# A change to a kernel

A Trainium2 kernel in raw Bass. Each change is traced through the code before it is run; then its result is given, and at the end why.

## The inputs

From the reference program:

~~~python
kernel_name = 'mk_macaron_d1_jaxref_r8_3f96a9'
~~~

The reference program's inputs, by name, type and shape:

~~~text
L0_attn_x: float32 [2, 1024, 128]
L0_attn_W_in: float32 [128, 128]
L0_attn_W_k: float32 [256, 128]
L0_attn_W_v: float32 [256, 128]
L0_attn_W_q: float32 [256, 128]
L0_attn_W_beta: float32 [256, 128]
L0_attn_b_beta: float32 [8, 32]
L0_attn_W_out: float32 [128, 256]
L0_ffn_centroids: float32 [64, 128]
L0_ffn_expert_biases: float32 [64]
L0_ffn_Ws_up: float32 [128, 64]
L0_ffn_Ws_down: float32 [64, 128]
L0_ffn_W_up: float32 [64, 128, 64]
L0_ffn_W_down: float32 [64, 64, 128]
~~~

## The kernel

This version passes the check below.

~~~python
from contextlib import ExitStack
import concourse.bass as bass
from concourse import mybir
F32 = mybir.dt.float32
ALU = mybir.AluOpType
ACT = mybir.ActivationFunctionType
AX = mybir.AxisListType
P = 128
D = 128
HEADS, N = 8, 32
M = HEADS * N
E, F = 64, 64
EC = E * F // P
B, T = 2, 1024
STEPS = 64
TILES = T // STEPS
G = 4
GRP = 16
NGRP = STEPS // GRP
RING = 32
HALF = STEPS // 2
W1 = N + 1
LN_EPS, NORM_EPS, SUM_EPS = 1e-5, 1e-6, 1e-8
CH = EC + 1
GD, GT, GA = 13, 3, 3
PD, PP, PT, PA = 9, 2, 3, 7
BCAST = 0
def macaron_program(nc, x, w_in, w_k, w_v, w_q, w_beta, b_beta, w_out, cent, ebias, ws_up, ws_down, w_up, w_down,
                    out, key_rows, query_rows):
    with ExitStack() as ctx:
        def sb(name, shape):
            return ctx.enter_context(nc.sbuf_tensor(name, shape, F32))
        def ps(name):
            return ctx.enter_context(nc.psum_tensor(name, [P, 512], F32))
        def sem(name):
            return ctx.enter_context(nc.semaphore(name))
        WU = sb("WU", [P, EC, 2, F])
        WD = sb("WD", [P, EC, D])
        WSU = sb("WSU", [P, F])
        WSD = sb("WSD", [F, D])
        CENT = sb("CENT", [P, E])
        EB = sb("EB", [P, E])
        WIN = sb("WIN", [P, D])
        WK = sb("WK", [P, M])
        WQ = sb("WQ", [P, M])
        WV = sb("WV", [P, M])
        WB = sb("WB", [P, M])
        WO = sb("WO", [P, 2, D])
        BB = sb("BB", [P, 2])
        IDENT = sb("IDENT", [P, P])
        SEL = sb("SEL", [E, E, F])
        POW = sb("POW", [P, 16])
        XA = sb("XA", [P, D])
        X1N = sb("X1N", [P, D])
        X1P = sb("X1P", [P, D])
        X2 = sb("X2", [P, D])
        OT = sb("OT", [P, D])
        XT = sb("XT", [P, 2, P])
        CT = sb("CT", [E, 2, P])
        HS = sb("HS", [P, 2, 2, P])
        HG = sb("HG", [P, 2, 2, P])
        HSH = sb("HSH", [F, 2, P])
        st = [sb(f"st{u}", [P, 6]) for u in range(3)]
        mv = [sb(f"mv{u}", [P, 2]) for u in range(3)]
        ve = [sb(f"ve{u}", [P, 1]) for u in range(3)]
        rstd = [sb(f"rstd{u}", [P, 1]) for u in range(3)]
        xn = [sb(f"xn{u}", [P, D]) for u in range(3)]
        biased = [sb(f"biased{u}", [P, E]) for u in range(2)]
        top8 = [sb(f"top8{u}", [P, 8]) for u in range(2)]
        rest = [sb(f"rest{u}", [P, E]) for u in range(2)]
        chosen = [sb(f"chosen{u}", [P, E]) for u in range(2)]
        th_aff = [sb(f"th_aff{u}", [P, E]) for u in range(2)]
        w2 = [sb(f"w2{u}", [P, E]) for u in range(2)]
        wsum = [sb(f"wsum{u}", [P, 3]) for u in range(2)]
        cw = [sb(f"cw{u}", [P, P]) for u in range(2)]
        XNT = sb("XNT", [P, P])
        XP = sb("XP", [P, P])
        KSQ = sb("KSQ", [P, M])
        KSS = sb("KSS", [P, 4, HEADS])
        KT = sb("KT", [P, HEADS, W1])
        QT = sb("QT", [P, M])
        VN = sb("VN", [P, 2, B, STEPS])
        BN = sb("BN", [P, 2, B, STEPS])
        BT = sb("BT", [P, 2, B, STEPS])
        KB = sb("KB", [P, STEPS, G, W1])
        QB = sb("QB", [P, STEPS, G, N])
        SR = sb("SR", [P, RING, G, W1])
        PR = sb("PR", [P, G, W1])
        DEL = sb("DEL", [P, G])
        WT = sb("WT", [P, G, N])
        QS = sb("QS", [P, G, N])
        UU = sb("UU", [P, G, N])
        PQ = sb("PQ", [P, STEPS, G, N])
        SQS = sb("SQS", [P, STEPS, G])
        CO = sb("CO", [P, 2, B, STEPS])
        up_ps = [ps("up0"), ps("up1")]
        acc = [ps("acc0"), ps("acc1")]
        cell_ps = ps("cell_ps")
        kq_ps = ps("kq_ps")
        vb_ps = ps("vb_ps")
        gate_ps = [ps("gate_ps"), vb_ps]
        weights_in = sem("weights_in")
        pool_consts, dve_consts = sem("pool_consts"), sem("dve_consts")
        x_in = sem("x_in")
        gd = [sem("gd0"), sem("gd1")]
        gp = [sem("gp0"), sem("gp1")]
        gt = [sem("gt0"), sem("gt1")]
        ga = [sem("ga0"), sem("ga1")]
        up_done, silu_done, gated, down_done = sem("up_done"), sem("silu_done"), sem("gated"), sem("down_done")
        x1_done, out_ready, out_stored = sem("x1_done"), sem("out_ready"), sem("out_stored")
        pd, pp, pt, pa = sem("pd"), sem("pp"), sem("pt"), sem("pa")
        k_stored, q_stored, v_placed, beta_placed = (sem(s) for s in ("k_stored", "q_stored", "v_placed", "beta_placed"))
        kb_in = [sem(f"kb_in{r}") for r in range(NGRP)]
        qb_in = [sem(f"qb_in{r}") for r in range(NGRP)]
        prod_done, delta_done, outer_done, u_done, s_done, bs_done, pq_done = (sem(s) for s in (
            "prod_done", "delta_done", "outer_done", "u_done", "s_done", "bs_done", "pq_done"))
        sq_done, osilu_done, co_done, y_done, x2_done = (sem(s) for s in (
            "sq_done", "osilu_done", "co_done", "y_done", "x2_done"))
        carried = sem("carried")
        def each_iteration(eng, body):
            body(0, (True, False, False))
            body(1, (True, True, False))
            with eng.Fori(2, TILES - 1) as k:
                body(k, (True, True, True))
            body(TILES - 1, (True, True, True))
            body(TILES, (False, True, True))
            body(TILES + 1, (False, False, True))
        def g_of(h):
            return slice(2 * h, 2 * h + 2)
        NW = 15
        block = ctx.enter_context(nc.Block())
        @block.sync
        def _(sp):
            sp.dma_start(XA[0:STEPS, :], x[0, 0:STEPS, :]).then_inc(x_in, 16)
            sp.dma_start(XA[STEPS:P, :], x[1, 0:STEPS, :]).then_inc(x_in, 16)
            for dst, src in ((CENT[:], cent), (EB[:], ebias.partition_broadcast(P)), (WSU[:], ws_up), (WSD[:], ws_down),
                             (WU[:], w_up.rearrange("(c m) d f -> d c m f", m=2)),
                             (WD[:], w_down.rearrange("(c m) f d -> (m f) c d", m=2)),
                             (WIN[:], w_in), (WK[:], w_k), (WQ[:], w_q), (WV[:], w_v), (WB[:], w_beta),
                             (WO[:], w_out.rearrange("(h p) d -> p h d", h=2)),
                             (BB[:], b_beta)):
                sp.dma_start(dst, src).then_inc(weights_in, 16)
            def iteration(k, has):
                if has[0]:
                    for b in range(B):
                        if b == 0:
                            sp.wait_ge(pd, k * PD + 8)
                        dst = key_rows.rearrange("s t (b h) w -> b t h s w", b=B)[b]
                        for h in range(2):
                            sp.dma_start(dst[:, h], KT[b * STEPS:(b + 1) * STEPS, 4 * h:4 * h + 4, :]).then_inc(k_stored, 16)
                    for b in range(B):
                        if b == 0:
                            sp.wait_ge(pa, k * PA + 4)
                        dst = query_rows.rearrange("s t (b h) w -> b t h s w", b=B)[b]
                        for h in range(2):
                            sp.dma_start(dst[:, h], QT[b * STEPS:(b + 1) * STEPS, 128 * h:128 * h + 128].rearrange(
                                "t (s w) -> t s w", s=4)).then_inc(q_stored, 16)
                    sp.wait_ge(x1_done, 2 * k + 2)
                    sp.sem_inc(carried, 1)
                    if not isinstance(k, int) or k + 1 < TILES:
                        for b in range(B):
                            sp.dma_start(XA[b * STEPS:(b + 1) * STEPS, :],
                                         x[b, bass.ds((k + 1) * STEPS, STEPS), :]).then_inc(x_in, 16)
                if has[2]:
                    sp.wait_ge(out_ready, k - 1)
                    sp.sem_inc(carried, 1)
                    for b in range(B):
                        sp.dma_start(out[b, bass.ds((k - 2) * STEPS, STEPS), :],
                                     OT[b * STEPS:(b + 1) * STEPS, :]).then_inc(out_stored, 16)
                if has[0]:
                    sp.wait_ge(k_stored, 64 * (k + 1))
                    sp.wait_ge(q_stored, 64 * (k + 1))
                    for r in range(NGRP):
                        if has[1]:
                            sp.wait_ge(pq_done, (k - 1) * STEPS + GRP * (r + 1))
                        for s in range(4):
                            rows = slice(N * s, N * s + N)
                            steps = slice(GRP * r, GRP * r + GRP)
                            sp.dma_start(KB[rows, steps, :, :].rearrange("p t g w -> p (t g w)"),
                                         key_rows[s, steps].rearrange("t g w -> (t g w)").partition_broadcast(N)).then_inc(kb_in[r], 16)
                            sp.dma_start(QB[rows, steps, :, :].rearrange("p t g w -> p (t g w)"),
                                         query_rows[s, steps].rearrange("t g w -> (t g w)").partition_broadcast(N)).then_inc(qb_in[r], 16)
                    for r in range(NGRP):
                        sp.wait_ge(kb_in[r], 64 * (k + 1))
                        sp.wait_ge(qb_in[r], 64 * (k + 1))
                    sp.sem_inc(carried, 1)
            each_iteration(sp, iteration)
            sp.wait_ge(out_stored, 32 * TILES)
        @block.gpsimd
        def _(pool):
            pool.memset(IDENT[:], 0.0).then_inc(pool_consts, 1)
            pool.memset(POW[:, 0:8], -0.5)
            pool.memset(POW[:, 8:16], 0.5).then_inc(pool_consts, 1)
            pool.wait_ge(pool_consts, 2)
            pool.affine_select(out=IDENT[:], in_=IDENT[:], compare_op=ALU.not_equal, fill=1.0, base=0,
                               pattern=[[-1, P]], channel_multiplier=1).then_inc(pool_consts, 1)
            pool.wait_ge(pool_consts, 3)
            pool.tensor_copy(SEL[:], IDENT[0:E, 0:E].unsqueeze(2).to_broadcast([E, E, F])).then_inc(pool_consts, 1)
            def iteration(k, has):
                for u, j in ((1, k - 2), (0, k)):
                    if has[2 if u else 0]:
                        pool.wait_ge(gd[u], j * GD + 3)
                        pool.tensor_tensor(rstd[u][:], ve[u][:], POW[:, 0:1], ALU.pow).then_inc(gp[u], 1)
                if has[0]:
                    pool.wait_ge(pd, k * PD + 3)
                    pool.tensor_tensor(rstd[2][:], ve[2][:], POW[:, 0:1], ALU.pow).then_inc(pp, 1)
                    pool.wait_ge(pd, k * PD + 5)
                    pool.tensor_tensor(KSS[:, 1, :], KSS[:, 0, :], POW[:, 8:16], ALU.pow).then_inc(pp, 1)
            each_iteration(pool, iteration)
        @block.tensor
        def _(pe):
            pe.wait_ge(weights_in, 16 * 13)
            pe.wait_ge(pool_consts, 4)
            pe.wait_ge(dve_consts, 2)
            def gate_step(u, j, n):
                if n == 1:
                    pe.wait_ge(gd[u], j * GD + 4)
                    pe.transpose(gate_ps[u][:, 0:P], xn[u][:], IDENT[:]).then_inc(gt[u], 1)
                elif n == 2:
                    pe.wait_ge(ga[u], j * GA + 1)
                    pe.matmul(gate_ps[u][:, P:P + E], XT[:, u, :], CENT[:], start=True, stop=True).then_inc(gt[u], 1)
                elif n == 3:
                    pe.wait_ge(gd[u], j * GD + 13)
                    pe.transpose(gate_ps[u][:, 0:P], cw[u][:], IDENT[:]).then_inc(gt[u], 1)
            def up(k, e):
                if e >= 2:
                    pe.wait_ge(silu_done, k * CH + e - 1)
                    pe.wait_ge(gated, k * EC + e - 1)
                if e < EC:
                    pe.matmul(up_ps[e % 2][:, 0:256], WU[:, e, :, :], XT[:, :, :], start=True, stop=True)
                    pe.matmul(up_ps[e % 2][:, 256:512], SEL[:, 2 * e:2 * e + 2, :],
                              CT[:, :, :], start=True, stop=True).then_inc(up_done, 1)
                else:
                    pe.matmul(up_ps[e % 2][0:F, 0:256], WSU[:], XT[:, :, :], start=True, stop=True).then_inc(up_done, 1)
            def down(k, e):
                if e < EC:
                    pe.wait_ge(gated, k * EC + e + 1)
                    for u in range(2):
                        ins = pe.matmul(acc[u][:, 0:D], HG[:, e % 2, u, :], WD[:, e, :], start=(e == 0), stop=False)
                else:
                    pe.wait_ge(silu_done, k * CH + e + 1)
                    for u in range(2):
                        ins = pe.matmul(acc[u][:, 0:D], HSH[:, u, :], WSD[:], start=False, stop=True)
                ins.then_inc(down_done, 1)
            def cell_inputs(k, n):
                if n == 1:
                    pe.wait_ge(pd, k * PD + 4)
                    pe.transpose(cell_ps[:, 384:512], xn[2][:], IDENT[:]).then_inc(pt, 1)
                elif n == 2:
                    pe.wait_ge(pa, k * PA + 1)
                    pe.matmul(gate_ps[0][:, 384:512], WIN[:], XNT[:], start=True, stop=True).then_inc(pt, 1)
                elif n == 3:
                    pe.wait_ge(pa, k * PA + 2)
                    pe.matmul(kq_ps[:, 0:M], XP[:], WK[:], start=True, stop=True)
                    pe.matmul(kq_ps[:, M:2 * M], XP[:], WQ[:], start=True, stop=True)
                    for h in range(2):
                        pe.matmul(vb_ps[:, P * h:P * h + P], WV[:, P * h:P * h + P], XP[:], start=True, stop=True)
                        ins = pe.matmul(vb_ps[:, M + P * h:M + P * h + P], WB[:, P * h:P * h + P], XP[:], start=True, stop=True)
                    ins.then_inc(pt, 1)
            def row_sums(j, half):
                pe.wait_ge(pq_done, j * STEPS + HALF * (half + 1))
                for c in range(N):
                    ins = pe.matmul(cell_ps[:, P * half:P * half + P],
                                    IDENT[:], PQ[:, HALF * half:HALF * half + HALF, :, c],
                                    start=(c == 0), stop=(c == N - 1))
                ins.then_inc(sq_done, 1)
            def cell_output(j):
                pe.wait_ge(co_done, j + 1)
                for h in range(2):
                    ins = pe.matmul(cell_ps[:, 256:384], CO[:, h, :, :], WO[:, h, :],
                                    start=(h == 0), stop=(h == 1))
                ins.then_inc(y_done, 1)
            def iteration(k, has):
                if has[2]:
                    cell_output(k - 2)
                for n in (1, 2, 3):
                    if has[2]:
                        gate_step(1, k - 2, n)
                    if has[0]:
                        gate_step(0, k, n)
                if has[2]:
                    pe.wait_ge(ga[1], (k - 2) * GA + 3)
                if has[0]:
                    pe.wait_ge(ga[0], k * GA + 3)
                up(k, 0)
                up(k, 1)
                for e in range(CH):
                    down(k, e)
                    if e + 2 < CH:
                        up(k, e + 2)
                if has[0]:
                    for n in (1, 2, 3):
                        cell_inputs(k, n)
                if has[1]:
                    row_sums(k - 1, 0)
                    row_sums(k - 1, 1)
            each_iteration(pe, iteration)
        @block.scalar
        def _(act):
            act.preload_act_table_set("silu_and_others")
            act.wait_ge(weights_in, 16 * 13)
            act.wait_ge(dve_consts, 2)
            def gate_step(u, j, n):
                if n == 1:
                    act.wait_ge(gt[u], j * GT + 1)
                    act.copy(XT[:, u, :], gate_ps[u][:, 0:P]).then_inc(ga[u], 1)
                elif n == 2:
                    act.wait_ge(gt[u], j * GT + 2)
                    act.activation(th_aff[u][:], gate_ps[u][:, P:P + E], ACT.Tanh, scale=0.5).then_inc(ga[u], 1)
                elif n == 3:
                    act.wait_ge(gt[u], j * GT + 3)
                    act.copy(CT[:, u, :], gate_ps[u][0:E, 0:P]).then_inc(ga[u], 1)
            def silu(k, e):
                act.wait_ge(up_done, k * CH + e + 1)
                if e < EC:
                    if e >= 2:
                        act.wait_ge(gated, k * EC + e - 1)
                    act.activation(HS[:, e % 2, :, :], up_ps[e % 2][:, 0:256], ACT.Silu).then_inc(silu_done, 1)
                else:
                    act.activation(HSH[:], up_ps[e % 2][0:F, 0:256], ACT.Silu).then_inc(silu_done, 1)
            def cell_inputs(k, n):
                if n == 1:
                    act.wait_ge(pt, k * PT + 1)
                    act.copy(XNT[:], cell_ps[:, 384:512]).then_inc(pa, 1)
                elif n == 2:
                    act.wait_ge(pt, k * PT + 2)
                    act.activation(XP[:], gate_ps[0][:, 384:512], ACT.Silu).then_inc(pa, 1)
                elif n == 3:
                    act.wait_ge(pt, k * PT + 3)
                    act.activation(KSQ[:], kq_ps[:, 0:M], ACT.Square).then_inc(pa, 1)
                elif n == 4:
                    if not isinstance(k, int) or k >= 1:
                        act.wait_ge(q_stored, 64 * k)
                    act.copy(QT[:], kq_ps[:, M:2 * M]).then_inc(pa, 1)
                elif n == 5:
                    if not isinstance(k, int) or k >= 1:
                        act.wait_ge(v_placed, NGRP * k)
                    act.copy(VN[:].rearrange("p h b t -> p (h b t)"), vb_ps[:, 0:M]).then_inc(pa, 1)
                elif n in (6, 7):
                    h = n - 6
                    if n == 6 and (not isinstance(k, int) or k >= 1):
                        act.wait_ge(beta_placed, k)
                    act.activation(BN[:, h, :, :].rearrange("p b t -> p (b t)"), vb_ps[:, M + P * h:M + P * h + P], ACT.Tanh,
                                   bias=HB[:, h:h + 1], scale=0.5).then_inc(pa, 1)
            HB = sb("HB", [P, 2])
            half_bias = sem("half_bias")
            act.mul(HB[:], BB[:], 0.5).then_inc(half_bias, 1)
            act.wait_ge(half_bias, 1)
            def decayed(j, t, h):
                act.wait_ge(s_done, j * 2 * STEPS + 2 * t + h + 1)
                for hh in range(2):
                    g = 2 * h + hh
                    ins = act.activation(QS[:, g, :], SR[:, (t - 1) % RING, g, 0:N], ACT.Identity,
                                         scale=BT[:, hh, h, t:t + 1])
                ins.then_inc(bs_done, 1)
            def new_state(j, t, h):
                act.wait_ge(u_done, j * 2 * STEPS + 2 * t + h + 1)
                act.activation(SR[:, t % RING, g_of(h), 0:N], UU[:, g_of(h), :], ACT.Tanh).then_inc(s_done, 1)
            def iteration(k, has):
                if has[2]:
                    act.wait_ge(sq_done, 2 * (k - 1))
                    act.activation(SQS[:].rearrange("p t g -> p (t g)"), cell_ps[:, 0:256], ACT.Silu).then_inc(osilu_done, 1)
                for n in (1, 2, 3):
                    if has[2]:
                        gate_step(1, k - 2, n)
                    if has[0]:
                        gate_step(0, k, n)
                for e in range(CH):
                    silu(k, e)
                if has[0]:
                    for n in range(1, PA + 1):
                        cell_inputs(k, n)
                if has[1]:
                    act.wait_ge(beta_placed, k)
                    for h in range(2):
                        decayed(k - 1, 0, h)
                    for t in range(STEPS):
                        for h in range(2):
                            new_state(k - 1, t, h)
                            if t + 1 < STEPS:
                                decayed(k - 1, t + 1, h)
            each_iteration(act, iteration)
        @block.vector
        def _(dve):
            dve.memset(SR[:], 0.0).then_inc(dve_consts, 1)
            dve.memset(KT[:, :, N:W1], 0.0)
            dve.memset(XT[:], 0.0)
            for u in range(2):
                dve.memset(cw[u][:, E:P], 0.0)
            dve.memset(CT[:], 0.0).then_inc(dve_consts, 1)
            dve.wait_ge(dve_consts, 1)
            dve.memset(SR[:, :, :, N:W1], 1.0).then_inc(s_done, 2)
            dve.wait_ge(weights_in, 16 * 13)
            def steady():
                dve.sem_inc(carried, 1)
            def normalise(u, src, n, done, per, j):
                if n == 1:
                    dve.bn_stats(st[u][:], src).then_inc(done, 1)
                elif n == 2:
                    dve.wait_ge(done, j * per + 1)
                    steady()
                    dve.bn_aggr(mv[u][:], st[u][:]).then_inc(done, 1)
                elif n == 3:
                    dve.wait_ge(done, j * per + 2)
                    dve.tensor_scalar(ve[u][:], mv[u][:, 1:2], LN_EPS, None, ALU.add).then_inc(done, 1)
                elif n == 4:
                    dve.tensor_scalar(xn[u][:], src, mv[u][:, 0:1], rstd[u][:], ALU.subtract, ALU.mult).then_inc(done, 1)
            def gate_step(u, j, n):
                src, done = (X2 if u else XA)[:], gd[u]
                if n == 1:
                    if u:
                        dve.wait_ge(x2_done, j + 1)
                    else:
                        dve.wait_ge(x_in, 32 * (j + 1))
                if n == 4:
                    dve.wait_ge(gp[u], j + 1)
                if n <= 4:
                    normalise(u, src, n, done, GD, j)
                elif n == 5:
                    dve.wait_ge(ga[u], j * GA + 2)
                    dve.tensor_tensor(biased[u][:], gate_ps[u][:, P:P + E], EB[:], ALU.add).then_inc(done, 1)
                elif n == 6:
                    dve.wait_ge(done, j * GD + 5)
                    steady()
                    dve.max(top8[u][:], biased[u][:]).then_inc(done, 1)
                elif n == 7:
                    dve.wait_ge(done, j * GD + 6)
                    steady()
                    dve.match_replace(rest[u][:], top8[u][:], biased[u][:], -3.0e38).then_inc(done, 1)
                elif n == 8:
                    dve.wait_ge(done, j * GD + 7)
                    dve.tensor_tensor(chosen[u][:], rest[u][:], biased[u][:], ALU.not_equal).then_inc(done, 1)
                elif n == 9:
                    dve.wait_ge(done, j * GD + 8)
                    dve.scalar_tensor_tensor(w2[u][:], th_aff[u][:], 1.0, chosen[u][:], ALU.add, ALU.mult).then_inc(done, 1)
                elif n == 10:
                    dve.wait_ge(done, j * GD + 9)
                    dve.tensor_reduce(wsum[u][:, 0:1], w2[u][:], AX.X, ALU.add).then_inc(done, 1)
                elif n == 11:
                    dve.wait_ge(done, j * GD + 10)
                    dve.tensor_scalar(wsum[u][:, 1:2], wsum[u][:, 0:1], 0.5, SUM_EPS, ALU.mult, ALU.add).then_inc(done, 1)
                elif n == 12:
                    dve.wait_ge(done, j * GD + 11)
                    dve.reciprocal(wsum[u][:, 2:3], wsum[u][:, 1:2]).then_inc(done, 1)
                elif n == 13:
                    dve.wait_ge(done, j * GD + 12)
                    dve.tensor_scalar(cw[u][:, 0:E], w2[u][:], wsum[u][:, 2:3], 0.5, ALU.mult, ALU.mult).then_inc(done, 1)
            def gate(k, e):
                dve.wait_ge(silu_done, k * CH + e + 1)
                if e >= 2:
                    dve.wait_ge(down_done, k * CH + e - 1)
                dve.tensor_tensor(HG[:, e % 2, :, :].rearrange("p u t -> p (u t)"), HS[:, e % 2, :, :].rearrange("p u t -> p (u t)"),
                                  up_ps[e % 2][:, 256:512], ALU.mult).then_inc(gated, 1)
            def ffn_sums(k, has):
                dve.wait_ge(down_done, (k + 1) * CH)
                if has[0]:
                    if not isinstance(k, int) or k >= 1:
                        dve.tensor_copy(X1P[:], X1N[:]).then_inc(x1_done, 1)
                    else:
                        dve.memset(X1P[:], 0.0).then_inc(x1_done, 1)
                    dve.wait_ge(x1_done, 2 * k + 1)
                    dve.scalar_tensor_tensor(X1N[:], acc[0][:, 0:D], 0.5, XA[:], ALU.mult, ALU.add).then_inc(x1_done, 1)
                if has[2]:
                    if not isinstance(k, int) or k > 2:
                        dve.wait_ge(out_stored, 32 * (k - 2))
                    dve.scalar_tensor_tensor(OT[:], acc[1][:, 0:D], 0.5, X2[:], ALU.mult, ALU.add).then_inc(out_ready, 1)
            def cell_inputs(k, n):
                if n == 1:
                    dve.wait_ge(x1_done, 2 * k + 2)
                if n == 4:
                    dve.wait_ge(pp, k * PP + 1)
                if n <= 4:
                    normalise(2, X1N[:], n, pd, PD, k)
                elif n == 5:
                    dve.wait_ge(pa, k * PA + 3)
                    dve.tensor_reduce(KSS[:, 0, :], KSQ[:].rearrange("p (h n) -> p h n", h=HEADS), AX.X, ALU.add).then_inc(pd, 1)
                elif n == 6:
                    dve.wait_ge(pp, k * PP + 2)
                    dve.tensor_scalar(KSS[:, 2, :], KSS[:, 1, :], NORM_EPS, -1.0, ALU.add, ALU.mult).then_inc(pd, 1)
                elif n == 7:
                    dve.wait_ge(pd, k * PD + 6)
                    dve.reciprocal(KSS[:, 3, :], KSS[:, 2, :]).then_inc(pd, 1)
                elif n == 8:
                    if not isinstance(k, int) or k >= 1:
                        dve.wait_ge(k_stored, 64 * k)
                    dve.wait_ge(pa, k * PA + 4)
                    dve.wait_ge(pd, k * PD + 7)
                    dve.tensor_tensor(KT[:, :, 0:N], kq_ps[:, 0:M].rearrange("p (h n) -> p h n", h=HEADS),
                                      KSS[:, 3, :].unsqueeze(2).to_broadcast([P, HEADS, N]), ALU.mult).then_inc(pd, 1)
                elif n == 9:
                    dve.wait_ge(pa, k * PA + 7)
                    dve.tensor_scalar(BN[:], BN[:], 0.5, 0.5, ALU.mult, ALU.add).then_inc(pd, 1)
            def place(k):
                dve.wait_ge(pd, k * PD + 9)
                dve.tensor_copy(BT[:], BN[:]).then_inc(beta_placed, 1)
                for r in range(NGRP):
                    dve.wait_ge(kb_in[r], 64 * (k + 1))
                    for b in range(B):
                        steps = slice(GRP * r, GRP * r + GRP)
                        ins = dve.tensor_copy(KB[:, steps, 2 * b:2 * b + 2, N], VN[:, :, b, steps].rearrange("p h t -> p t h"))
                    ins.then_inc(v_placed, 1)
            def n_of(j, t, h):
                return j * 2 * STEPS + 2 * t + h + 1
            def prod(j, t, h):
                if h == 0 and t % GRP == 0:
                    dve.wait_ge(v_placed, NGRP * j + t // GRP + 1)
                dve.wait_ge(s_done, n_of(j, t, h))
                dve.tensor_tensor(PR[:, g_of(h), :], SR[:, (t - 1) % RING, g_of(h), :], KB[:, t, g_of(h), :],
                                  ALU.mult).then_inc(prod_done, 1)
            def delta(j, t, h):
                dve.wait_ge(prod_done, n_of(j, t, h))
                dve.tensor_reduce(DEL[:, g_of(h)], PR[:, g_of(h), :], AX.X, ALU.add).then_inc(delta_done, 1)
            def outer(j, t, h):
                dve.wait_ge(delta_done, n_of(j, t, h))
                dve.tensor_tensor(WT[:, g_of(h), :], KB[:, t, g_of(h), 0:N],
                                  DEL[:, g_of(h)].unsqueeze(2).to_broadcast([P, 2, N]), ALU.mult).then_inc(outer_done, 1)
            def add(j, t, h):
                dve.wait_ge(outer_done, n_of(j, t, h))
                dve.wait_ge(bs_done, n_of(j, t, h))
                dve.tensor_tensor(UU[:, g_of(h), :], QS[:, g_of(h), :], WT[:, g_of(h), :], ALU.subtract).then_inc(u_done, 1)
            def times_q(j, t):
                if t % GRP == 0:
                    dve.wait_ge(qb_in[t // GRP], 64 * (j + 1))
                if t % HALF == 0 and (not isinstance(j, int) or j >= 1):
                    dve.wait_ge(sq_done, 2 * (j - 1) + t // HALF + 1)
                dve.wait_ge(s_done, n_of(j, t, 1) + 2)
                dve.tensor_tensor(PQ[:, t, :, :], SR[:, t % RING, :, 0:N], QB[:, t, :, :], ALU.mult).then_inc(pq_done, 1)
            def iteration(k, has):
                if has[2]:
                    j = k - 2
                    dve.wait_ge(osilu_done, j + 1)
                    dve.tensor_tensor(CO[:].rearrange("p h b t -> p t b h"), SQS[:].rearrange("p t (b h) -> p t b h", b=B),
                                      cell_ps[:, 0:256].rearrange("p (t b h) -> p t b h", b=B, h=2), ALU.mult).then_inc(co_done, 1)
                    dve.wait_ge(y_done, j + 1)
                    x1 = X1N if isinstance(k, int) and k > TILES else X1P
                    dve.tensor_tensor(X2[:], cell_ps[:, 256:384], x1[:], ALU.add).then_inc(x2_done, 1)
                for n in range(1, GD + 1):
                    if has[2]:
                        gate_step(1, k - 2, n)
                    if has[0]:
                        gate_step(0, k, n)
                for e in range(EC):
                    gate(k, e)
                ffn_sums(k, has)
                if has[0]:
                    for n in range(1, PD + 1):
                        cell_inputs(k, n)
                if has[1]:
                    j = k - 1
                    for t in range(STEPS):
                        prod(j, t, 0)
                        if t:
                            add(j, t - 1, 1)
                        delta(j, t, 0)
                        outer(j, t, 0)
                        if t:
                            times_q(j, t - 1)
                        prod(j, t, 1)
                        add(j, t, 0)
                        delta(j, t, 1)
                        outer(j, t, 1)
                    add(j, STEPS - 1, 1)
                    times_q(j, STEPS - 1)
                if has[0]:
                    place(k)
            each_iteration(dve, iteration)
def kernel(L0_attn_x, L0_attn_W_in, L0_attn_W_k, L0_attn_W_v, L0_attn_W_q, L0_attn_W_beta, L0_attn_b_beta, L0_attn_W_out,
           L0_ffn_centroids, L0_ffn_expert_biases, L0_ffn_Ws_up, L0_ffn_Ws_down, L0_ffn_W_up, L0_ffn_W_down):
    import numpy as np
    import concourse.bacc as bacc
    from concourse.bass_utils import run_bass_kernel_spmd
    nc = bacc.Bacc("TRN2", target_bir_lowering=False, num_devices=1)
    laid_out = {
        "x": L0_attn_x, "w_in": L0_attn_W_in.T, "w_k": L0_attn_W_k.T, "w_v": L0_attn_W_v.T, "w_q": L0_attn_W_q.T,
        "w_beta": L0_attn_W_beta.T, "b_beta": L0_attn_b_beta.reshape(2, P).T, "w_out": L0_attn_W_out.T, "cent": L0_ffn_centroids.T,
        "ebias": L0_ffn_expert_biases, "ws_up": L0_ffn_Ws_up, "ws_down": L0_ffn_Ws_down, "w_up": L0_ffn_W_up,
        "w_down": L0_ffn_W_down,
    }
    arrays, args = {}, []
    for name, a in laid_out.items():
        a = np.ascontiguousarray(a)
        arrays[f"in_{name}"] = a
        args.append(nc.dram_tensor(f"in_{name}", a.shape, F32, kind="ExternalInput").ap())
    args.append(nc.dram_tensor("out_y", (B, T, D), F32, kind="ExternalOutput").ap())
    args.append(nc.dram_tensor("key_rows", (4, STEPS, G, W1), F32, kind="Internal").ap())
    args.append(nc.dram_tensor("query_rows", (4, STEPS, G, N), F32, kind="Internal").ap())
    macaron_program(nc, *args)
    r = run_bass_kernel_spmd(nc, [arrays], core_ids=[0])
    return r.results[0]["out_y"]
~~~

## The check

Each version is built for the chip and then run in the instruction-level simulator with its race detector on. The run must end, and the outputs must be finite and agree with the reference within bounds. A version can fail by a data race, a semaphore race, a deadlock, NaN or inf, wrong values, a read of memory that it has not written, or a refusal by the build. The simulator fills memory that was never written with NaN and refuses most reads of bytes that still belong to an earlier tile. The race detector takes semaphore waits and drains, with what follows from them, as order. Queue order serves between TensorE's matmuls and transposes, except in the row-tile case below; on another engine it does not order a compute instruction's write after an earlier compute instruction's read, whatever the distance. It also counts as data races, when nothing orders them, two engines on one PSUM bank and 32-partition quadrant, reads included; two matmuls from different row tiles of one tiling mode into one bank and quadrant; and two Pool instructions in which different Q7 cores both read or both write the same 16 partitions, the cores being counted from each operand's start partition. A wait on an engine's compute instruction covers its earlier compute instructions. Most reads of SBUF or PSUM bytes last written under another tensor's name are refused, padding included.

## Change 1, to the kernel above

~~~diff
--- before.py
+++ after.py
@@ -22,6 +22,18 @@
 W1 = N + 1
 LN_EPS, NORM_EPS, SUM_EPS = 1e-5, 1e-6, 1e-8
 CH = EC + 1
+SLOTS = 2 * STEPS
+GATE_AT = (8, 19)
+GATE_DVE = (0, 1, 2, 4, 9, 10, 11, 12, 13, 14, 15, 16, 17)
+GATE_ACT = (6, 8, 19)
+CELL_OUT_ACT, CELL_OUT_DVE = 12, (13, 17)
+FFN_AT, FFN_SPAN = 38, 52
+SUMS_AT = 92
+INPUTS_AT = 94
+INPUTS_DVE = (0, 1, 2, 4, 10, 12, 13, 14, 15)
+INPUTS_ACT = (5, 7, 9, 10, 11, 12, 13)
+def ffn_slot(e):
+    return FFN_AT + e * FFN_SPAN // EC
 GD, GT, GA = 13, 3, 3
 PD, PP, PT, PA = 9, 2, 3, 7
 BCAST = 0
@@ -197,7 +209,7 @@
             pool.wait_ge(pool_consts, 3)
             pool.tensor_copy(SEL[:], IDENT[0:E, 0:E].unsqueeze(2).to_broadcast([E, E, F])).then_inc(pool_consts, 1)
             def iteration(k, has):
-                for u, j in ((1, k - 2), (0, k)):
+                for u, j in ((0, k), (1, k - 2)):
                     if has[2 if u else 0]:
                         pool.wait_ge(gd[u], j * GD + 3)
                         pool.tensor_tensor(rstd[u][:], ve[u][:], POW[:, 0:1], ALU.pow).then_inc(gp[u], 1)
@@ -272,12 +284,17 @@
                 ins.then_inc(y_done, 1)
             def iteration(k, has):
                 if has[2]:
+                    row_sums(k - 2, 1)
+                if has[0]:
+                    gate_step(0, k, 1)
+                    gate_step(0, k, 2)
+                if has[2]:
                     cell_output(k - 2)
-                for n in (1, 2, 3):
-                    if has[2]:
+                if has[0]:
+                    gate_step(0, k, 3)
+                if has[2]:
+                    for n in (1, 2, 3):
                         gate_step(1, k - 2, n)
-                    if has[0]:
-                        gate_step(0, k, n)
                 if has[2]:
                     pe.wait_ge(ga[1], (k - 2) * GA + 3)
                 if has[0]:
@@ -293,7 +310,6 @@
                         cell_inputs(k, n)
                 if has[1]:
                     row_sums(k - 1, 0)
-                    row_sums(k - 1, 1)
             each_iteration(pe, iteration)
         @block.scalar
         def _(act):
@@ -356,29 +372,33 @@
             def new_state(j, t, h):
                 act.wait_ge(u_done, j * 2 * STEPS + 2 * t + h + 1)
                 act.activation(SR[:, t % RING, g_of(h), 0:N], UU[:, g_of(h), :], ACT.Tanh).then_inc(s_done, 1)
-            def iteration(k, has):
-                if has[2]:
+            def background(k, has, slot):
+                if has[2] and slot == CELL_OUT_ACT:
                     act.wait_ge(sq_done, 2 * (k - 1))
                     act.activation(SQS[:].rearrange("p t g -> p (t g)"), cell_ps[:, 0:256], ACT.Silu).then_inc(osilu_done, 1)
-                for n in (1, 2, 3):
-                    if has[2]:
-                        gate_step(1, k - 2, n)
-                    if has[0]:
-                        gate_step(0, k, n)
+                for n in range(GA):
+                    if has[0] and slot == GATE_AT[0] + GATE_ACT[n]:
+                        gate_step(0, k, n + 1)
+                    if has[2] and slot == GATE_AT[1] + GATE_ACT[n]:
+                        gate_step(1, k - 2, n + 1)
                 for e in range(CH):
-                    silu(k, e)
-                if has[0]:
-                    for n in range(1, PA + 1):
-                        cell_inputs(k, n)
+                    if slot == ffn_slot(e):
+                        silu(k, e)
+                for n in range(PA):
+                    if has[0] and slot == INPUTS_AT + INPUTS_ACT[n]:
+                        cell_inputs(k, n + 1)
+            def iteration(k, has):
                 if has[1]:
                     act.wait_ge(beta_placed, k)
                     for h in range(2):
                         decayed(k - 1, 0, h)
-                    for t in range(STEPS):
-                        for h in range(2):
+                for t in range(STEPS):
+                    for h in range(2):
+                        if has[1]:
                             new_state(k - 1, t, h)
                             if t + 1 < STEPS:
                                 decayed(k - 1, t + 1, h)
+                        background(k, has, 2 * t + h)
             each_iteration(act, iteration)
         @block.vector
         def _(dve):
@@ -490,15 +510,16 @@
                 elif n == 9:
                     dve.wait_ge(pa, k * PA + 7)
                     dve.tensor_scalar(BN[:], BN[:], 0.5, 0.5, ALU.mult, ALU.add).then_inc(pd, 1)
-            def place(k):
-                dve.wait_ge(pd, k * PD + 9)
+            def place_beta(j):
+                dve.wait_ge(pd, (j + 1) * PD)
                 dve.tensor_copy(BT[:], BN[:]).then_inc(beta_placed, 1)
-                for r in range(NGRP):
-                    dve.wait_ge(kb_in[r], 64 * (k + 1))
-                    for b in range(B):
-                        steps = slice(GRP * r, GRP * r + GRP)
-                        ins = dve.tensor_copy(KB[:, steps, 2 * b:2 * b + 2, N], VN[:, :, b, steps].rearrange("p h t -> p t h"))
-                    ins.then_inc(v_placed, 1)
+            def place_v(j, r):
+                dve.wait_ge(kb_in[r], 64 * (j + 1))
+                dve.wait_ge(pa, j * PA + 5)
+                for b in range(B):
+                    steps = slice(GRP * r, GRP * r + GRP)
+                    ins = dve.tensor_copy(KB[:, steps, 2 * b:2 * b + 2, N], VN[:, :, b, steps].rearrange("p h t -> p t h"))
+                ins.then_inc(v_placed, 1)
             def n_of(j, t, h):
                 return j * 2 * STEPS + 2 * t + h + 1
             def prod(j, t, h):
@@ -525,44 +546,59 @@
                     dve.wait_ge(sq_done, 2 * (j - 1) + t // HALF + 1)
                 dve.wait_ge(s_done, n_of(j, t, 1) + 2)
                 dve.tensor_tensor(PQ[:, t, :, :], SR[:, t % RING, :, 0:N], QB[:, t, :, :], ALU.mult).then_inc(pq_done, 1)
-            def iteration(k, has):
-                if has[2]:
-                    j = k - 2
+            def cell_output(j, x1, n):
+                if n == 1:
                     dve.wait_ge(osilu_done, j + 1)
                     dve.tensor_tensor(CO[:].rearrange("p h b t -> p t b h"), SQS[:].rearrange("p t (b h) -> p t b h", b=B),
                                       cell_ps[:, 0:256].rearrange("p (t b h) -> p t b h", b=B, h=2), ALU.mult).then_inc(co_done, 1)
+                else:
                     dve.wait_ge(y_done, j + 1)
-                    x1 = X1N if isinstance(k, int) and k > TILES else X1P
                     dve.tensor_tensor(X2[:], cell_ps[:, 256:384], x1[:], ALU.add).then_inc(x2_done, 1)
-                for n in range(1, GD + 1):
-                    if has[2]:
-                        gate_step(1, k - 2, n)
-                    if has[0]:
-                        gate_step(0, k, n)
+            def background(k, has, slot):
+                if has[2]:
+                    for n in range(2):
+                        if slot == CELL_OUT_DVE[n]:
+                            cell_output(k - 2, X1N if isinstance(k, int) and k > TILES else X1P, n + 1)
+                for n in range(GD):
+                    if has[0] and slot == GATE_AT[0] + GATE_DVE[n]:
+                        gate_step(0, k, n + 1)
+                    if has[2] and slot == GATE_AT[1] + GATE_DVE[n]:
+                        gate_step(1, k - 2, n + 1)
                 for e in range(EC):
-                    gate(k, e)
-                ffn_sums(k, has)
-                if has[0]:
-                    for n in range(1, PD + 1):
-                        cell_inputs(k, n)
+                    if slot == ffn_slot(e) + 1:
+                        gate(k, e)
+                if slot == SUMS_AT:
+                    ffn_sums(k, has)
+                for n in range(PD):
+                    if has[0] and slot == INPUTS_AT + INPUTS_DVE[n]:
+                        cell_inputs(k, n + 1)
+            def iteration(k, has):
+                j = k - 1
                 if has[1]:
-                    j = k - 1
-                    for t in range(STEPS):
+                    place_beta(j)
+                    place_v(j, 0)
+                for t in range(STEPS):
+                    if has[1]:
+                        if t % GRP == GRP - 2 and t + 2 < STEPS:
+                            place_v(j, t // GRP + 1)
                         prod(j, t, 0)
                         if t:
                             add(j, t - 1, 1)
                         delta(j, t, 0)
+                    background(k, has, 2 * t)
+                    if has[1]:
                         outer(j, t, 0)
                         if t:
                             times_q(j, t - 1)
                         prod(j, t, 1)
                         add(j, t, 0)
                         delta(j, t, 1)
+                    background(k, has, 2 * t + 1)
+                    if has[1]:
                         outer(j, t, 1)
+                if has[1]:
                     add(j, STEPS - 1, 1)
                     times_q(j, STEPS - 1)
-                if has[0]:
-                    place(k)
             each_iteration(dve, iteration)
 def kernel(L0_attn_x, L0_attn_W_in, L0_attn_W_k, L0_attn_W_v, L0_attn_W_q, L0_attn_W_beta, L0_attn_b_beta, L0_attn_W_out,
            L0_ffn_centroids, L0_ffn_expert_biases, L0_ffn_Ws_up, L0_ffn_Ws_down, L0_ffn_W_up, L0_ffn_W_down):
~~~

### Trace

1. Hunks in order.
 - Constants: slot tables `GATE_*`, `CELL_OUT_*`, `FFN_*`, `SUMS_AT`, `INPUTS_*`, and `ffn_slot`; no memory.
 - Pool: order of the two gate `pow` steps swapped (`gd`, `gp`).
 - TensorE: `row_sums(k - 2, 1)` moves to the head of the next iteration; `cell_output` and the gate steps are reordered (`cell_ps`, `gate_ps`, `vb_ps`).
 - ScalarE: all non-recurrent work becomes `background` at slots inside the recurrence.
 - VectorE: `place` splits into `place_beta` and `place_v`, now run for tile k-1 in iteration k; the rest becomes `background`.

2. Slot coverage. EC = 64*64/128 = 32, CH = 33. `ffn_slot(0)`=38, `ffn_slot(31)`=38+50=88, `ffn_slot(32)`=90; the steps are 1 or 2, so each e has its own slot. The last gate is at 89, sums at 92, inputs on VectorE at 94..109 and on ScalarE at 99..107. All are under 128, and each list has 13, 3, 9 and 7 entries as GD, GA, PD and PA require. Every step runs exactly once.

3. Can the interleave deadlock? ScalarE slot a runs after `new_state` index a, which needs `u_done` from VectorE `add` index a. `add(t,0)` is issued between VectorE slots 2t and 2t+1; `add(t,1)` is issued before slot 2t+2. So a VectorE step at slot s may need ScalarE slots up to s-1, and a ScalarE step at a may need VectorE slots up to a.
 - Gate 0: VectorE n=4 at 12, ScalarE n=1 at 14, n=2 at 16, VectorE n=5 at 17, n=13 at 25, ScalarE n=3 at 27. All within the rule.
 - Gate 1: 23, then 25, 27, then n=5 at 28, n=13 at 36, ScalarE 38.
 - Cell output: ScalarE 12, VectorE 13 and 17.
 - FFN: silu at f, gate at f+1; silu 32 at 90, sums at 92.
 - Inputs: n=4 at 98, ScalarE 99, 101, 103, VectorE n=5 at 104, ScalarE 104..107, VectorE n=8 at 108, n=9 at 109.
 Every pair satisfies the rule.

4. Does TensorE's fixed order add a cycle? It runs `row_sums(k-2,1)`, gate 0 steps 1 and 2, `cell_output`, gate 0 step 3, then gate 1. `cell_output` needs `co_done` from slot 13. Gate 1 step 1 sits behind gate 0 step 3, which needs slot 25; ScalarE reads gate 1 step 1 at slot 25, after VectorE 25. At ScalarE slot 27, gate 1 step 2 comes before gate 0 step 3; TensorE has already issued gate 0 step 3 without needing that copy. Then `up(k,0)` waits `ga[1]` (slot 38), and `silu(k,0)` follows at 38. No cycle. Pool takes gate 0 (needed at 12), gate 1 (23), then cell inputs (98): same order as VectorE.

5. `row_sums` counts. Iteration 1 issues (0,0); iteration 2 issues (0,1) then (1,0); iteration 17 issues (15,1). ScalarE waits `sq_done` 2*(k-1): at k=2 that is 2, at k=17 it is 32, both reached. `times_q(k-1, 0)` waits 2(k-2)+1, given by the end of iteration k-1; t=32 waits 2(k-2)+2, given by the head of iteration k. The PQ halves are protected.

6. Could a bank clear or conflict spoil `cell_ps`? Between half 0 and half 1 no matmul into that bank now intervenes, since `cell_inputs` precedes half 0. Half 1's `start` clears bits, not data, and half 0 is already complete. `row_sums(k-2,1)` waits for all `pq_done` of tile k-2, issued after VectorE's slot-17 read in iteration k-1. The `XNT` copy was waited through `pa`+1. The `cell_output` matmul follows `co_done`, whose producer waited `osilu_done`. In iteration 16, without cell inputs, `row_sums(15,0)` waits for pq step 31, issued at t=32, after the slot-17 X2 read. Closed.

7. Other banks. `vb_ps` doubles as `gate_ps[1]`: can the gate 1 transpose meet a read of V or beta from tile k-1? It waits `gd[1]` step 4, which VectorE issues after `dve.wait_ge(pa, k * PA + 7)` of the previous iteration. The next V matmuls come after `pe.wait_ge(ga[1], ...+3)`, and the VectorE read of `biased` precedes step 13. `gate_ps[0][:,384:512]` is read before `pa`+2, which TensorE awaits. For `kq_ps`, VectorE waits `pa`+4, and the next write is behind the next tile's `pd`+4.

8. KB and V. `place_v(j,0)` runs at the start, r=1,2,3 at t=14,30,46; `prod` at t=0,16,32,48 waits `v_placed` 4j+1..4j+4, all given beforehand. Does the load for the next tile overwrite a block early? `sp.wait_ge(pq_done, (k - 1) * STEPS + GRP * (r + 1))` follows `outer` on the same block, and the later `place_v` waits `kb_in[r]` 64(j+1). No increments of the following tile can reach that semaphore before this wait, because they follow the same `pq_done`.
 VN is rewritten by ScalarE at slot 105 after `v_placed` 4k; the last placing is at t=46, slot 92. No hang and no overwrite.

9. Beta. `place_beta(k-1)` waits pd = 9k, then increments `beta_placed` to k. ScalarE waits k before both decaying and rewriting BN. Could BT be overwritten while ScalarE still scales with it? `add(63,1)` of the tile before waited `bs_done` for all its decays. Closed.

10. Removed ordering: write after read on VectorE. X2 is written at slot 17 after the OT read at slot 92 of iteration k-1; later waits on `pd`, or in iteration 16 on `prod_done`, cover that read. X1P is written at slot 92 after its slot-17 read; gate 1 n=1 waits `x2_done`. X1P then holds x1 of tile k-2 at slot 17, and at k=17 X1N holds tile 15. X1N's write follows the `pd` wait in `place_beta`. WT and UU rewrites are behind `s_done`, which follows `u_done`. HG rewrites follow `down_done` of the whole previous tile.

11. ScalarE's own targets: XT and CT follow `gt`, which covers TensorE's earlier reads; the Trainium skill says matmuls start and complete in program order. HS at e=0,1 follows `up_done`, behind TensorE's `gated` waits. SQS follows `u_done` of later VectorE work. QT waits `q_stored` 64k, issued by the queue in iteration k-1.

12. SP: iteration k waits for VectorE slot 108 of k, then sums, then `pq_done` of k. VectorE in k needs only loads issued in k-1. At the ends: iterations 0 and 17 have no recurrence, so slots run plainly in the same relative order. No new operand shape, buffer or engine appears; the SBUF total is unchanged.

13. Weighing: no fault was found. The riskiest access is `row_sums(k - 2, 1)` moved into the next iteration while PQ and `cell_ps` are reused; `times_q`'s `sq_done` wait and the `pq_done` wait close it. The slot tables just respect the one-slot rule. The forecast is that the version will pass.

Verdict before the run: it passes the check (chance of passing: 90 in 100).

### Result

The version passed the check.

## Why change 1 passed

A near version deadlocked:

~~~text
DeadlockException: Deadlock detected!
simulate(): machine quiescent with 11 timeline(s) still parked — deadlock:
  Core 0: DVE waits for PL, PL waits for DVE.
  The program has branches, so an instruction said to be still to come may never run.
  Core 0: DVE is stuck at I-7854 (TensorScalarPtr, kernel.py:427): gp0 (Sem106) is 2 and must be >= 3. PL I-418 (TensorTensor, kernel.py:215) would add 1, but comes 2 instructions after I-412, where PL is stuck; 1 more instruction would add to it.
[cut]
~~~

From that version to this one:

~~~diff
--- before.py
+++ after.py
@@ -210,5 +210,5 @@
             pool.tensor_copy(SEL[:], IDENT[0:E, 0:E].unsqueeze(2).to_broadcast([E, E, F])).then_inc(pool_consts, 1)
             def iteration(k, has):
-                for u, j in ((1, k - 2), (0, k)):
+                for u, j in ((0, k), (1, k - 2)):
                     if has[2 if u else 0]:
                         pool.wait_ge(gd[u], j * GD + 3)
~~~

The interleave could most easily have broken in the Pool queue. VectorE no longer alternates steps 1 to 4 of the two gates. `GATE_AT = (8, 19)` puts gate 0's `ve` step (n=3) at slot 10 and its `rstd` use (n=4) at 12. Gate 1's same steps come at 21 and 23. Pool runs its queue in order, so its two `pow` steps must follow that order, and `for u, j in ((0, k), (1, k - 2)):` makes them do so.

The near version kept `((1, k - 2), (0, k))`. In its first iteration with both gates, k=2, Pool first waits for `gd[1]` to reach 3, which VectorE supplies only at slot 21. VectorE stops at slot 12 on `dve.wait_ge(gp[u], j + 1)` with u=0, j=2. The message agrees: "gp0 (Sem106) is 2 and must be >= 3", and the Pool instruction that would add 1 comes 2 instructions after I-412, where Pool is stuck. That I-412 is held by `gd[1]` is likely; the message as printed does not name the semaphore.

In the kernel before the change the old order was safe, because VectorE issued steps 1 to 3 of both gates before step 4 of either. The rule, that in-order queues must not wait on each other crosswise, follows from the code and the message.

On a chip. No chip run of this version is shown, and a pass in the simulator leaves that open.

The trace in hindsight. The forecast was right. Step 4 decided it: "Pool takes gate 0 (needed at 12), gate 1 (23), then cell inputs (98): same order as VectorE" is the property that the near version lacks, and the slots recount correctly. Step 13 names the moved `row_sums` as the riskiest access, while the near run broke on the Pool order, which step 4 had closed. Step 4 leaves out that `cell_output` on TensorE also sits behind `ga[0]` step 1, at ScalarE slot 14; VectorE's slot 17 allows that. No step rested on left-out lines. The pass settles, for the simulator only, the doubts about `cell_ps`, BT and VN reuse.

To carry over. When a change staggers two work streams that were interleaved on one engine, check that every helper queue serving both, Pool's `pow` loop among them here, takes them in an order in which the in-order queues do not wait on each other crosswise; walk the first iteration in which both are active.
